# A change to a kernel

A Trainium2 kernel in raw Bass. Each change is traced through the code before it is run; then its result is given, and at the end why.

## The inputs

The reference program's inputs, by name, type and shape:

~~~text
x: float32 [64, 128, 512]
fside_Bx2_0: float32 [64, 2]
condB_angle: float32 [64]
itok_B_0_7: int32 [64]
itok_B_0_2: int32 [64]
itok_B_0_8: int32 [64]
L1_cond_wi: float32 [2048, 512]
L1_cond_wo: float32 [512, 2048]
L1_cond_common_wi_a: float32 [16, 512]
L1_cond_common_wi_b: float32 [2048, 16]
L1_cond_common_wo_a: float32 [16, 2048]
L1_cond_common_wo_b: float32 [512, 16]
L1_cond_experts_wi_a: float32 [8, 16, 512]
L1_cond_experts_wi_b: float32 [8, 2048, 16]
L1_cond_experts_wo_a: float32 [8, 16, 2048]
L1_cond_experts_wo_b: float32 [8, 512, 16]
L2_cond_W1: float32 [512, 128]
L2_cond_b1: float32 [128]
L2_cond_v: float32 [128]
L3_cond_W1: float32 [10, 512, 128]
L3_cond_b1: float32 [10, 128]
L3_cond_W2: float32 [10, 128, 512]
L3_cond_b2: float32 [10, 512]
L3_cond_gamma: float32 [10, 512]
L3_cond_beta: float32 [10, 512]
~~~

## The kernel

This version passes the check below. Parts that the changes do not touch are left out, as marked.

~~~python
import numpy as np
import concourse.bass as bass
from concourse import mybir
from contextlib import ExitStack
T = 128
D = 512
F = 2048
KT = D // 128
FT = F // 128
E, R = 8, 16
NL = 10
A = 128
ALPHA = 2.0
EPS = 1e-5
BIG = 1e30
ACT_UP = 16.0
W_UP = 64.0
PS_DOWN = 1.0 / (ACT_UP * W_UP)
RING = 8
LAG = 6
PARTS = ((0, 0), (0, 1), (1, 0))
RY = (T - 1) / D
RX = (D - 1) / T
GP = 8
NG = 8
Q = GP * GP
HALF = Q // 2
LOADED = 32
TAPS = 3
SW, SS = 76, 32
LEFT = 2 * SS
NS = (D + LEFT) // SS + 1
PADY = 5
ROWS = 144
SLOT = NS * ROWS * SW
SLOTS = 4
RUN = 4 * SW + 44
OFF_MAX = 2 * SW + 39
NT = 3 * NG
XLO, XHI = -float(LEFT), float(D)
YLO, YHI = -float(PADY), float(T)
ALU = mybir.AluOpType
ACT = mybir.ActivationFunctionType
fp32, i32, f16, bf16 = mybir.dt.float32, mybir.dt.int32, mybir.dt.float16, mybir.dt.bfloat16
def build(nc, x, fside, angle, tok_expert, tok_prompt, tok_lang, wi, wo, cwi_a, cwi_b, cwo_a, cwo_b,
          ewi_a, ewi_b, ewo_a, ewo_b, aW1, ab1, av, lW1, lb1, lW2, lb2, lgamma, lbeta, out):
    B = x.shape[0]
    NP = B // 2
    ctx = ExitStack()
    with ctx:
        def sb(name, shape, dt=fp32):
            return ctx.enter_context(nc.sbuf_tensor(name, shape, dt))
        def sem(name):
            return ctx.enter_context(nc.semaphore(name))
        def ap(handle, offset, dims):
            return bass.AP(handle.tensor, offset, dims)
        strips = nc.dram_tensor("strips", (SLOTS, NS, ROWS, SW), fp32).ap()
        ia_dram = nc.dram_tensor("ia_dram", (E, 128, KT * 4 * R), f16).ap()
        ib_dram = nc.dram_tensor("ib_dram", (E, 2, 2, R, F), f16).ap()
        oa_dram = nc.dram_tensor("oa_dram", (E, 128, FT * 2 * R), f16).ap()
        ob_dram = nc.dram_tensor("ob_dram", (E, 4, R, 2 * D), f16).ap()
        frac_dram = nc.dram_tensor("frac_dram", (B, 2 * Q), fp32).ap()
        offs_dram = nc.dram_tensor("offs_dram", (B, Q), i32).ap()
        mask_dram = nc.dram_tensor("mask_dram", (3, T, T), fp32).ap()
        group_dram = nc.dram_tensor("group_dram", (128, B, NT), fp32).ap()
        wiT = sb("wiT", [128, 2, KT, F], f16)
        woT = sb("woT", [128, 2, FT, D], f16)
        N_IA, N_OA = KT * 4 * R, FT * 2 * R
        experts = sb("experts", [128, E * (N_IA + N_OA) + 2 * F + 2 * D], f16)
        cuts_all = np.cumsum([0, E * N_IA, 2 * F, E * N_OA, 2 * D]).tolist()
        ia_all, ib_all, oa_all, ob_all = (experts[:, a:b] for a, b in zip(cuts_all[:-1], cuts_all[1:]))
        cuts_now = np.cumsum([0, 2 * N_IA, F, 2 * N_OA, 2 * D]).tolist()
        ia_now, ib_now, oa_now, ob_now = (experts[:, a:b] for a, b in zip(cuts_now[:-1], cuts_now[1:]))
        ewiaT = ia_now.rearrange("p (k t s c) -> p k t s c", k=2, t=KT, s=2)
        ewibT = ib_now
        ewoaT = oa_now.rearrange("p (k t c) -> p k t c", k=2, t=FT)
        ewobT = ob_now.rearrange("p (s d) -> p s d", s=2)
        aw1 = sb("aw1", [128, KT, A])
        ab1c = sb("ab1c", [A, 1])
        avc = sb("avc", [A, 1])
        vneg = sb("vneg", [A, T])
        lb2_parts = sb("lb2_parts", [96, D], bf16)
        ident = sb("ident", [128, 128])
        prompt_mask = sb("prompt_mask", [T, 3, T])
        is_prefix = sb("is_prefix", [128, B])
        is_postfix = sb("is_postfix", [128, B])
        inv_count = sb("inv_count", [128, B])
        lb1_img = sb("lb1_img", [A, B])
        lang_hot = sb("lang_hot", [128, B])
        lang_row = sb("lang_row", [1, B], i32)
        expert_row = sb("expert_row", [1, B], i32)
        prompt_row = sb("prompt_row", [1, B], i32)
        N_WIN, N_PROD, N_TAPS = 2 * NG * RUN, TAPS * TAPS * D // 2, 2 * TAPS * D
        work = sb("work", [128, N_WIN + N_PROD + N_TAPS])
# ... lines 95 to 110 left out
        hidden = sb("hidden", [128, 4, 2 * T])
        hidden_parts = sb("hidden_parts", [128, 2, RING, 2 * T], f16)
        low_i = sb("low_i", [128, 2 * T], f16)
        low_o = sb("low_o", [128, 2 * T], f16)
        x2 = sb("x2", [T, 2, 2, D])
        xT = sb("xT", [128, 2, KT, T])
# ... lines 117 to 138 left out
        NA = B + 1
# ... lines 140 to 151 left out
        banks = [ctx.enter_context(nc.psum_tensor(f"bank{n}", [128, 512], fp32)) for n in range(8)]
        up_ps = [banks[0], banks[1]]
        down_ps = [banks[2], banks[3]]
        low_ps = banks[4]
        tr_ps = banks[5]
        mid_ps = banks[6]
# ... lines 158 to 201 left out
        down_done = sem("down_done")
        low_o_ps = sem("low_o_ps")
        low_o_hi = sem("low_o_hi")
        low_o_ready = sem("low_o_ready")
        ffn_done = sem("ffn_done")
        x2_ready = sem("x2_ready")
# ... lines 208 to 234 left out
        def ge(eng, s, n):
            if not isinstance(n, int) or n > 0:
                eng.wait_ge(s, n)
        def there(i, first):
            return not isinstance(i, int) or first <= i < NP + first
        room = woT[:, :, :, :].rearrange("p s t d -> p (s t d)").bitcast(fp32)
        st_ewib = room[:, 0:2048].rearrange("p (t e r) -> p t e r", e=E, r=R)
# ... lines 242 to 246 left out
        x2_flat = x2[:, :, :, :].rearrange("p q k d -> p (q k d)")
        parts_flat = hidden_parts[:, :, :, :].rearrange("p s r t -> p (s r t)").bitcast(fp32)
        st_wi = [room[:, 6144:8192], x2_flat]
        st_wo = [parts_flat, x2_flat]
# ... lines 251 to 259 left out
        def load_wi(eng, r):
            eng.dma_start(st_wi[r % 2].rearrange("p (t d) -> p t d", t=4),
                          wi[r * 512:(r + 1) * 512, :].rearrange("(t p) d -> p t d", p=128)).then_inc(wi_in[r % 2], 16)
        def load_wo(eng, r):
            eng.dma_start(st_wo[r % 2].rearrange("p (t f) -> p t f", t=4),
                          wo[:, r * 512:(r + 1) * 512].rearrange("(t p) f -> p t f", p=128)).then_inc(wo_in[r % 2], 16)
# ... lines 266 to 298 left out
        CORR, SMALL = 2, 4
# ... lines 300 to 304 left out
        def _(sp):
# ... lines 306 to 324 left out
            def clear_strips(n):
                flat = strips[n * half:(n + 1) * half].rearrange("k s r c -> (k s r c)").rearrange("(p n) -> p n", p=128)
                for a, b in zip(cuts[:-1], cuts[1:]):
                    sp.dma_start(flat[:, a:b], zeros[:, 0:b - a]).then_inc(strips_zero[n], 16)
            clear_strips(0)
            load_wi(sp, 1)
            def load_strips(a, k, par):
                s = 2 * par + k
                ge(sp, gathered[k], 16 * NG * (a - 1))
                img = x[bass.ds(a * 2 + k, 1)].squeeze(0)
                rows = slice(PADY, PADY + T)
                src = bass.AP(img.tensor, img.offset, [[SS, NS - 5], [D, T], [1, SW]])
                sp.dma_start(strips[s, 2:NS - 3, rows, :], src).then_inc(strips_in[s], 16)
                for n in range(2):
                    before = LEFT - n * SS
                    sp.dma_start(strips[s, n, rows, before:SW], img[:, 0:SW - before]).then_inc(strips_in[s], 16)
                    left = LEFT - n * SS
                    sp.dma_start(strips[s, NS - 3 + n, rows, 0:left], img[:, D - left:D]).then_inc(strips_in[s], 16)
            def load_pix(a, k, par):
                s = 2 * par + k
                ge(sp, win_used, a * 2 + (k - 3))
                sp.dma_start(frac_pix[:, s, :], frac_dram[bass.ds(a * 2 + k, 1), :].broadcast_to([128, 2 * Q])).then_inc(pix_in[s], 16)
                sp.dma_start(offs[:, s, :], offs_dram[bass.ds(a * 2 + k, 1), :]).then_inc(pix_in[s], 16)
                sp.dma_start(group_now[:, s, :], group_dram[:, bass.ds(a * 2 + k, 1), :].squeeze(1)).then_inc(pix_in[s], 16)
            def load_x(a, k, q):
                if isinstance(a, int) and a < 2:
                    ge(sp, x1_ready, a * 2 + (k - 1))
                else:
                    sp.wait_ge(x2_ready, a * 2 + (k - 3))
                sp.dma_start(xs[:, q, k, :], x[bass.ds(a * 2 + k, 1)].squeeze(0)).then_inc(x_in[k], 16)
            def publish_experts():
                sp.wait_ge(ev_dve, splits[at_job[("ewib", 3)] + 1])
                sp.dma_start(ia_dram.rearrange("e p n -> p e n"), ia_all.rearrange("p (e n) -> p e n", e=E)).then_inc(experts_out, 16)
                sp.dma_start(oa_dram.rearrange("e p n -> p e n"), oa_all.rearrange("p (e n) -> p e n", e=E)).then_inc(experts_out, 16)
                for c in range(4):
                    for e in range(E):
                        sp.dma_start(ob_dram[e, c], ob_all[e * R:(e + 1) * R, :]).then_inc(experts_out, 16)
                for c in range(2):
                    for e in range(E):
                        sp.dma_start(ib_dram[e, c].rearrange("s r f -> r s f"),
                                     ib_all[e * R:(e + 1) * R, :].rearrange("p (s f) -> p s f", s=2)).then_inc(experts_out, 16)
                sp.wait_ge(experts_out, 16 * (2 + 6 * E))
            def pick_expert(n):
                return bass.ds(sp.value_load(expert_row[0:1, bass.ds(n, 1)], min_val=0, max_val=E - 1), 1)
            def load_expert_in(a):
                ge(sp, up_done, a * FT)
                for k in range(2):
                    pick = pick_expert(a * 2 + k)
                    sp.dma_start(ewiaT[:, k].rearrange("p t s c -> p (t s c)"), ia_dram[pick].squeeze(0)).then_inc(expert_i_in, 16)
                    sp.dma_start(ewibT[k * 64:(k + 1) * 64, :], ib_dram[pick].squeeze(0).rearrange("c s r f -> (c s r) f")).then_inc(expert_i_in, 16)
            def load_expert_oa(a):
                picks = [pick_expert(a * 2 + k) for k in range(2)]
                ge(sp, down_done, a * FT)
                for k, pick in enumerate(picks):
                    sp.dma_start(ewoaT[:, k].rearrange("p t c -> p (t c)"), oa_dram[pick].squeeze(0)).then_inc(expert_oa_in, 16)
            def load_expert_ob(a):
                picks = [pick_expert(a * 2 + k) for k in range(2)]
                ge(sp, x2_ready, a * 2)
                for k, pick in enumerate(picks):
                    sp.dma_start(ob_now[k * 64:(k + 1) * 64, :], ob_dram[pick].squeeze(0).rearrange("c r d -> (c r) d")).then_inc(expert_ob_in, 16)
            def load_lang(c, k):
                lang = sp.value_load(lang_row[0:1, bass.ds(c * 2 + k, 1)], min_val=0, max_val=NL - 1)
                pick = bass.ds(lang, 1)
                sp.dma_start(lw1[:, k, :, :], lW1[pick].squeeze(0).rearrange("(t p) a -> p t a", p=128)).then_inc(lang_in[k], 16)
                sp.dma_start(lw2[:, k, :], lW2[pick].squeeze(0)).then_inc(lang_in[k], 16)
                sp.dma_start(gamma_b[:, k, :], lgamma[pick, :].broadcast_to([T, D])).then_inc(lang_in[k], 16)
            def load_mask(c, k):
                prompt = sp.value_load(prompt_row[0:1, bass.ds(c * 2 + k, 1)], min_val=0, max_val=2)
                ge(sp, probs_ready, c * 2 + (k - 1))
                sp.dma_start(masked[:, k, :], mask_dram[bass.ds(prompt, 1)].squeeze(0)).then_inc(mask_in[k], 16)
            def store(c, k):
                sp.wait_ge(y_ready, c * 2 + (k + 1))
                sp.dma_start(out[bass.ds(c * 2 + k, 1)].squeeze(0), y[:, k, :]).then_inc(stored[k], 16)
# ... lines 398 to 425 left out
            def body(i, q):
                if there(i, 0):
                    load_expert_oa(i)
                for k in range(2):
                    if there(i, -1):
                        load_x(i + 1, k, 1 - q)
                if there(i, 0):
                    load_expert_ob(i)
                for k in range(2):
                    if there(i, 1):
                        load_mask(i - 1, k)
                for k in range(2):
                    if there(i, 2):
                        store(i - 2, k)
                for k in range(2):
                    if there(i, 1):
                        load_lang(i - 1, k)
                for k in range(2):
                    if there(i, -3):
                        load_strips(i + 3, k, 1 - q)
                        if isinstance(i, int) and i == -1 and k == 1:
                            publish_experts()
                            load_expert_in(0)
                        load_pix(i + 3, k, 1 - q)
                if there(i, -1) and not (isinstance(i, int) and i == -1):
                    load_expert_in(i + 1)
# ... lines 452 to 463 left out
        def _(pool):
# ... lines 465 to 470 left out
            g.memset(low_i[:, :], 0.0).then_inc(consts_ready, 1)
            g.memset(low_o[:, :], 0.0).then_inc(consts_ready, 1)
            g.memset(no_offset[:, :], 0).then_inc(pool_chain, 1)
            g.iota(part_i[:, 0:1], pattern=[[0, 1]], base=0, channel_multiplier=1).then_inc(consts_ready, 1)
# ... lines 475 to 492 left out
            def gather(a, k, par):
# ... lines 494 to 501 left out
                for gi in range(NG):
                    at = gather_now[:, k, gi:gi + 1]
                    g.indirect_dma_start(out=win[:, k, gi, :], out_offset=None, in_=flat,
                                         in_offset=bass.IndirectOffsetOnAxis(at, 0)).then_inc(gathered[k], 16)
            def deviations(c):
                count = [0]
                def link(ins):
                    count[0] += 1
                    ins.then_inc(pool_chain, 1)
                    pool.wait_ge(pool_chain, count[0])
# ... lines 512 to 520 left out
            def add_beta(c, q):
                picks = [bass.ds(pool.value_load(lang_row[0:1, bass.ds(c * 2 + k, 1)], min_val=0, max_val=NL - 1), 1)
                         for k in range(2)]
                for k, pick in enumerate(picks):
                    pool.wait_ge(adapt_read, c * 2 + (k + 1))
                    g.dma_start(x2[:, q, k, :], lbeta[pick, :].broadcast_to([T, D]), accum_op=ALU.add).then_inc(beta_in[k], 16)
            def body(i, q):
                if there(i, 2):
                    add_beta(i - 2, q)
                    deviations(i - 2)
                for k in range(2):
                    if there(i, -2):
                        gather(i + 2, k, q)
# ... lines 534 to 543 left out
        def _(dve):
            v = nc.vector
            chain = [0]
            def link(ins):
                chain[0] += 1
                ins.then_inc(set_chain, 1)
                dve.wait_ge(set_chain, chain[0])
# ... lines 551 to 568 left out
            PI = 3.1415925
# ... lines 570 to 581 left out
            link(v.tensor_scalar(trig[:, 1, :], r, float(np.pi / 2), None, ALU.add))
            link(v.tensor_scalar(step, trig[:, 1, :], PI, float(-2 * np.pi), ALU.is_gt, ALU.mult))
            link(v.tensor_tensor(trig[:, 1, :], trig[:, 1, :], step, ALU.add))
            v.tensor_scalar(trig[:, :, :], trig[:, :, :], PI, -PI, ALU.min, ALU.max).then_inc(set_ready, 1)
# ... lines 586 to 602 left out
            sin, cos = sincos[:, 0, :], sincos[:, 1, :]
            low = trig
            link(v.tensor_scalar(low[:, 0, :], sin, 0.0, None, ALU.max))
            link(v.tensor_scalar(low[:, 1, :], cos, 0.0, None, ALU.min))
            link(v.tensor_tensor(low[:, 0, :], low[:, 1, :], low[:, 0, :], ALU.subtract))
            link(v.tensor_scalar(ang[:, :], sin, 0.0, None, ALU.min))
            link(v.tensor_tensor(low[:, 1, :], low[:, 1, :], ang[:, :], ALU.add))
            link(v.tensor_scalar(low[:, :, :], low[:, :, :], float(GP - 1), None, ALU.mult))
            def floor(value, whole_i, whole, over):
                evacuate_low(1)
                link(v.tensor_copy(whole_i, value))
                link(v.tensor_copy(whole, whole_i))
                link(v.tensor_tensor(over, whole, value, ALU.is_gt))
                link(v.tensor_tensor(whole, whole, over, ALU.subtract))
            xs_flat = xs[:, 1, :, :].rearrange("p k d -> p (k d)")
            x1T_flat = x1T[:, :, :, :].rearrange("p s k t -> p (s k t)").bitcast(fp32)
            M = B * NG
# ... lines 620 to 623 left out
            for ax in range(2):
# ... lines 625 to 629 left out
                link(v.tensor_tensor(pos, pos, other, ALU.subtract if ax == 0 else ALU.add))
                link(v.tensor_tensor(ang[:, 0:B], shift[:, :, ax], low[:, ax, 0:B], ALU.add))
                link(v.tensor_tensor(shape(pos), shape(pos), wide(ang[:, 0:B]), ALU.add))
                rate, mid, lo, hi = (RY, (T - 1) / 2, YLO, YHI) if ax == 0 else (RX, (D - 1) / 2, XLO, XHI)
# ... lines 634 to 657 left out
            for ax in range(2):
# ... lines 659 to 661 left out
                link(v.tensor_tensor(a1, a1, a2, ALU.subtract if ax == 0 else ALU.add))
                link(v.tensor_scalar(a1, a1, low[0:B, ax, B:NA], RY if ax == 0 else RX, ALU.subtract, ALU.mult))
                link(v.tensor_scalar(a1, a1, 0.0, None, ALU.max))
                floor(a1, pix_offs, a2, a3)
# ... lines 666 to 674 left out
            for n in range(2):
                link(v.tensor_copy(lb2_parts[:, :], lb2_stage))
                for m in range(n + 1, 3):
                    rows = slice(32 * m, 32 * m + 32)
                    link(v.tensor_tensor(lb2_stage[rows, :], lb2_stage[rows, :], lb2_parts[rows, :], ALU.subtract))
            v.tensor_copy(lb2_parts[:, :], lb2_stage).then_inc(set_ready, 1)
            evacuate_low(11)
# ... lines 682 to 686 left out
            def add_fractions(a, k, h, par):
                m = slice(h * D // 2, (h + 1) * D // 2)
                if h == 0:
                    dve.wait_ge(pix_in[2 * par + k], (a - par) * 24 + 48)
                for ax in range(2):
                    fg = group_now[:, 2 * par + k, ax * NG:(ax + 1) * NG]
                    fp = frac_pix[:, 2 * par + k, ax * Q + h * HALF:ax * Q + (h + 1) * HALF].rearrange("p (j i) -> p j i", i=GP)
                    v.tensor_tensor(tap_rows[:, ax, 0, m].rearrange("p (j g i) -> p j g i", g=NG, i=GP),
                                    fg.unsqueeze(1).unsqueeze(3).broadcast_to([128, GP // 2, NG, GP]),
                                    fp.unsqueeze(2).broadcast_to([128, GP // 2, NG, GP]),
                                    ALU.add).then_inc(tap_sums, 1)
            for h in range(2):
                add_fractions(0, 0, h, 0)
            def body(i, q, first=True, second=True):
# ... lines 701 to 703 left out
                def link(ins):
                    count[0] += 1
                    ins.then_inc(dve_chain, 1)
                    dve.wait_ge(dve_chain, count[0])
                def take_offsets(k, w=w, par=1 - q):
                    dve.wait_ge(pix_in[2 * par + k], (w - par) * 24 + 48)
                    count[0] += 1
                    v.tensor_copy(offs_now[:, :], offs[:, 2 * par + k, :]).then_inc(dve_chain, 1)
                def load_offsets(h, part):
                    n = LOADED // 2
                    first = h * HALF + part * n
                    v.load(regs[part * n:(part + 1) * n], offs_now[0:1, first:first + n])
                def products(k, h, start, end, w=w):
                    n = w * 2 + k
                    if h == 0 and start == 0:
                        dve.wait_ge(gathered[k], w * (16 * NG) + 16 * NG)
                    for m in range(start, end):
                        j, row = m // GP, m % GP
                        if m == 0:
                            dve.wait_ge(taps_ready, n * 2 + (h + 1))
                        at = v.snap(regs[m], min_val=0, max_val=OFF_MAX)
                        first = win[:, k, :, bass.ds(at, 1)]
                        seen = bass.AP(first.tensor, first.offset, [first.ap[0], [RUN, NG], [SW, TAPS], [1, TAPS]])
                        wx = tap[:, 1, :, h * (GP // 2) + j, :, row].rearrange("p t g -> p g t")
                        last = v.tensor_tensor(prods[:, :, :, j, :, row].rearrange("p a b g -> p g b a"), seen,
                                               wx.unsqueeze(2).broadcast_to([128, NG, TAPS, TAPS]), ALU.mult)
                    if end == HALF and h == 1:
                        last.then_inc(win_used, 1)
                        dve.wait_ge(win_used, n + 1)
                    elif end == HALF:
                        link(last)
                def sums(k, h, then=None):
# ... lines 736 to 746 left out
                        add_fractions(w + 1, 0, h, q)
                    count[0] += 1
                    v.tensor_tensor(warp_sum[:, half], total[:, 0], total[:, 1], ALU.add).then_inc(dve_chain, 1)
                    if then is not None:
                        load_offsets(then, 1)
                    dve.wait_ge(dve_chain, count[0])
                    link(v.tensor_tensor(warp_sum[:, half], warp_sum[:, half], total[:, 2], ALU.add))
                def add_warp(k):
                    link(v.transpose(warped.rearrange("p (w c j) -> p j w c", w=2, j=GP),
                                     warp_sum[:, :].rearrange("p (j w c) -> p j w c", w=2, j=GP)))
                    dve.wait_ge(x_in[k], w * 16 + 16)
                    x1 = xs[:, 1 - q, k, :]
                    v.tensor_tensor(x1, x1, warped, ALU.add).then_inc(x1_ready, 1)
                    dve.wait_ge(x1_ready, w * 2 + (k + 1))
                def residual(k):
                    dve.wait_ge(ffn_done, c * 2 + (k + 1))
                    v.scalar_tensor_tensor(x2[:, 1 - q, k, :], down_ps[k][:, :], PS_DOWN, xs[:, 1 - q, k, :],
                                           ALU.mult, ALU.add).then_inc(x2_ready, 1)
                def low_part(out, ps, high_ready, ready):
                    for k in range(2):
                        cols = slice(k * T, (k + 1) * T)
                        high, low = (out[k * 64 + n * 32:k * 64 + (n + 1) * 32, cols] for n in range(2))
                        dve.wait_ge(high_ready, i * 2 + (k + 1))
                        v.scalar_tensor_tensor(low, ps[k * 64:k * 64 + 32, cols], ALPHA / W_UP, high,
                                               ALU.mult, ALU.subtract).then_inc(ready, 1)
                def hidden_low(g):
                    if not ffn:
                        evacuate_low(4 if g < 7 else len(jobs))
                    else:
                        f = 2 * g
                        dve.wait_ge(hidden_hi, i * FT + (f + 2))
                        v.tensor_tensor(hidden_parts[:, 1, f % RING:f % RING + 2, :], hidden[:, f % 4:f % 4 + 2, :],
                                        hidden_parts[:, 0, f % RING:f % RING + 2, :], ALU.subtract).then_inc(hidden_ready, 1)
                def x1T_low(k):
                    dve.wait_ge(x1T_hi, w * 2 + (k + 1))
                    cols = slice(k * T, (k + 1) * T)
                    v.scalar_tensor_tensor(x1T[:, 1, :, cols], up_ps[k][:, :].rearrange("p (t c) -> p t c", t=KT), ACT_UP,
                                           x1T[:, 0, :, cols], ALU.mult, ALU.subtract).then_inc(x1T_ready, 1)
                def mask_scores(k):
                    n = c * 2 + k
                    now = masked[:, k, :]
                    dve.wait_ge(mask_in[k], c * 16 + 16)
                    dve.wait_ge(score_ps, n + 1)
                    link(v.memset(neg_max[:, k:k + 1], 0.0))
                    v.tensor_tensor_reduce(out=now, in0=mid_ps[:, 0:T], in1=now, scale=1.0, scalar=3e38,
                                           op0=ALU.add, op1=ALU.min, accum_out=neg_max[:, k:k + 1]).then_inc(masked_ready, 1)
                def add_pooled(k):
                    n = c * 2 + k
                    ps, x3 = pool_scale[:, k:k + 1], x2[:, 1 - q, k, :]
                    if k == 0:
                        dve.wait_ge(probs_ready, n + 2)
                        link(v.reciprocal(pool_scale[:, :], row_sum[:, :]))
                        link(v.tensor_tensor(pool_scale[:, :], pool_scale[:, :], inv_count[:, bass.ds(n, 2)], ALU.mult))
                    dve.wait_ge(pooled_ps, n + 1)
                    v.scalar_tensor_tensor(x3, wide_ps[:, :], ps, x3, ALU.mult, ALU.add).then_inc(x3_ready, 1)
                def adapted(k):
                    n = c * 2 + k
                    yk = y[:, k, :]
                    dve.wait_ge(adapt_ps, n + 1)
                    ge(dve, stored[k], c * 16)
                    v.tensor_tensor(yk, wide_ps[:, :], x2[:, 1 - q, k, :], ALU.add).then_inc(adapt_read, 1)
                def statistics(b, k):
                    yk = y[:, k, :]
                    dve.wait_ge(adapt_read, b * 2 + (k + 1))
                    link(v.bn_stats(stats[:, k, :], yk))
                    link(v.bn_aggr(mv[:, k, :], stats[:, k, :]))
                    dve.wait_ge(lang_in[k], b * 48 + 48)
                    link(v.scalar_tensor_tensor(yk, yk, mv[:, k, 0:1], gamma_b[:, k, :], ALU.subtract, ALU.mult))
                def finish(b):
                    dve.wait_ge(scale_ready, b + 1)
                    for k in range(2):
                        dve.wait_ge(beta_in[k], b * 16 + 16)
                        v.scalar_tensor_tensor(y[:, k, :], y[:, k, :], rstd[:, k:k + 1], x2[:, q, k, :],
                                               ALU.mult, ALU.add).then_inc(y_ready, 1)
                def guess_deviations():
                    link(v.tensor_scalar(var_eps[:, :], mv[:, :, 1], EPS, None, ALU.add))
                    link(v.tensor_scalar(guess_i[:, :], var_eps[:, :].bitcast(i32), 1, None, ALU.arith_shift_right))
                    v.tensor_scalar(rstd[:, :].bitcast(i32), guess_i[:, :], -1.0, float(0x5F3759DF), ALU.mult, ALU.add).then_inc(guess_ready, 1)
                dve.sem_clear(dve_chain)
                ahead = there(i, -2)
                if first:
                    if isinstance(i, int) and i == -1:
                        take_offsets(0)
                        dve.wait_ge(dve_chain, count[0])
# ... lines 831 to 835 left out
                    if ffn:
                        low_part(low_i, mid_ps, low_i_hi, low_i_ready)
                    if there(i, 2):
                        statistics(i - 2, 1)
# ... lines 840 to 885 left out
                    adapted(0)
                if warp:
                    if ahead:
                        take_offsets(0, w + 1, q)
                    sums(1, 1, 0 if ahead else None)
                    add_warp(1)
                hidden_low(7)
                if warp:
                    x1T_low(0)
                if tail:
                    adapted(1)
                if warp:
                    x1T_low(1)
                if tail:
                    statistics(c, 0)
                if ahead:
                    products(0, 0, 0, 16, w + 1)
                if ffn:
                    low_part(low_o, low_ps, low_o_hi, low_o_ready)
            for i in range(-1, 3):
                body(i, i % 2)
            body(3, 1, second=False)
            with dve.Fori(2, NP // 2 - 1) as i:
                body(i * 2 - 1, 1, first=False)
                body(i * 2, 0)
                body(i * 2 + 1, 1, second=False)
            body(NP - 3, 1, first=False)
            for i in range(NP - 2, NP + 2):
                body(i, i % 2)
        @block.scalar
        def _(act):
            s = nc.scalar
            act.wait_ge(set_ready, 2)
            s.activation(sincos[:, :, :], trig[:, :, :], ACT.Sin).then_inc(sin_ready, 1)
            tap_rows = taps.rearrange("p (x t m) -> p x t m", x=2, t=TAPS)
            def hat(a, k, h):
                n = a * 2 + k
                before, mid, after = (tap_rows[:, :, t, h * D // 2:(h + 1) * D // 2] for t in range(TAPS))
                act.wait_ge(tap_sums, n * 4 + (h * 2 + 2))
                s.activation(mid, before, ACT.Abs).then_inc(hat_mid, 1)
                s.activation(after, before, ACT.Relu)
                act.wait_ge(hat_mid, n * 2 + (h + 1))
                s.activation(mid, mid, ACT.Identity, scale=-1.0, bias=one[:, 0:1])
                s.activation(before, before, ACT.Relu, scale=-1.0).then_inc(taps_ready, 1)
            hats_after = {15: [(0, 0, 0), (0, 0, 1)], 27: [(0, 1, 0)], 35: [(0, 1, 1)], splits[-1]: [(1, 0, 0)]}
            for n, job in enumerate(jobs):
                dst, src, factor = job_ends(*job)
                act.wait_ge(pe_set, n + 1)
                for high in dst[0] if job[0] == "ewia" else [dst[0]]:
                    last = s.activation(high, src, ACT.Copy, scale=factor)
                last.then_inc(ev_act, 1)
                if job[0] not in plain:
# ... lines 938 to 950 left out
            def body(i, q):
                c, w = i - 1, i + 1
                ffn, tail, warp = there(i, 0), there(i, 1), there(i, -1)
                def copy_T(k, filled):
                    act.wait_ge(filled, c * 2 + (k + 1))
                    s.activation(xT[:, k, :, :].rearrange("p t c -> p (t c)"), tr_ps[:, :], ACT.Copy).then_inc(xT_ready, 1)
                def attend(k):
                    act.wait_ge(att_ps, c * 2 + (k + 1))
                    s.activation(att[:, k, :], mid_ps[:, 0:T], ACT.Tanh, bias=ab1c[:, 0:1]).then_inc(att_ready, 1)
                def exponentials(k):
                    act.wait_ge(masked_ready, c * 2 + (k + 1))
                    s.activation(probs[:, k, :], masked[:, k, :], ACT.Exp, bias=neg_max[:, k:k + 1], scale=-1.0,
                                 accum_out=row_sum[:, k:k + 1]).then_inc(probs_ready, 1)
                def copy_probs(k):
                    act.wait_ge(probsT_ps, c * 2 + (k + 1))
                    s.activation(probsT[:, k, :], mid_ps[:, 0:T], ACT.Copy).then_inc(probsT_ready, 1)
                def adapter_relu(k):
                    act.wait_ge(h_ps, c * 2 + (k + 1))
                    s.activation(hA[:, k, :], mid_ps[:, 0:T], ACT.Relu, bias=lb1_now[:, k:k + 1]).then_inc(h_ready, 1)
                steps = {2: [(copy_T, 0, x2T_ps)], 3: [(copy_T, 1, x2T_ps), (attend, 0)], 4: [(attend, 1)],
                         6: [(exponentials, 0)], 7: [(exponentials, 1)], 8: [(copy_probs, 0)], 9: [(copy_probs, 1)],
                         11: [(copy_T, 0, x3T_ps)], 12: [(copy_T, 1, x3T_ps)],
                         13: [(adapter_relu, 0)], 14: [(adapter_relu, 1)]}
                act.sem_clear(act_chain)
                ge(act, h_ready, c * 2)
                ge(act, adapt_ps, c * 2)
                if tail:
                    s.activation(lb1_now[:, :], lb1_img[:, bass.ds(c * 2, 2)], ACT.Copy).then_inc(act_chain, 1)
                    s.activation(lang_now[:, :, :], lang_hot[0:96, bass.ds(c * 2, 2)].unsqueeze(2).broadcast_to([96, 2, T]),
                                 ACT.Copy).then_inc(lang_ready, 1)
                    act.wait_ge(act_chain, 1)
                def project(out, ps, filled, ready):
                    act.wait_ge(filled, i + 1)
                    for k in range(2):
                        rows, cols = slice(k * 64, k * 64 + 32), slice(k * T, (k + 1) * T)
                        s.activation(out[rows, cols], ps[rows, cols], ACT.Copy, scale=ALPHA / W_UP).then_inc(ready, 1)
                if ffn:
                    project(low_i, mid_ps, low_i_ps, low_i_hi)
                hats = {}
                if warp and not (isinstance(i, int) and i == -1):
                    hats = {5: (i + 1, 0, 1), 8: (i + 1, 1, 0), 11: (i + 1, 1, 1)}
                    if there(i, -2):
                        hats[15] = (i + 2, 0, 0)
                for f in range(FT):
                    if ffn:
                        act.wait_ge(up_done, i * FT + (f + 1))
                        ge(act, hidden_ready, i * (FT // 2) + (f // 2 - 1))
                        s.activation(hidden[:, f % 4, :], up_ps[f % 2][:, 0:2 * T], ACT.Relu, scale=1.0 / W_UP)
                        ge(act, down_done, i * FT + (f - RING + 1))
                        s.activation(hidden_parts[:, 0, f % RING, :], up_ps[f % 2][:, 0:2 * T], ACT.Relu,
                                     scale=1.0 / W_UP).then_inc(hidden_hi, 1)
                    if tail:
                        for step in steps.get(f, []):
                            step[0](*step[1:])
                    if f in hats:
                        hat(*hats[f])
                if warp:
                    for k in range(2):
                        act.wait_ge(x1T_ps, w * 2 + (k + 1))
                        s.activation(x1T[:, 0, :, k * T:(k + 1) * T], up_ps[k][:, :].rearrange("p (t c) -> p t c", t=KT),
                                     ACT.Copy, scale=ACT_UP).then_inc(x1T_hi, 1)
                if ffn:
                    project(low_o, low_ps, low_o_ps, low_o_hi)
            for i in range(-1, 4):
                body(i, i % 2)
            with act.Fori(1, NP // 4 - 1) as i:
                for n in range(4):
                    body(i * 4 + n, n % 2)
            for i in range(NP - 4, NP + 2):
                body(i, i % 2)
        @block.tensor
        def _(pe):
            t = nc.tensor
            def transposes(dst, src, width=128):
                for n in range(4):
                    last = t.transpose(dst[:, n * 128:(n + 1) * 128], src(n), ident[:, :])
                return last
            def tile(n):
                return slice(n * 128, (n + 1) * 128)
            def images(k):
                return slice(k * T, (k + 1) * T)
            pe.wait_ge(consts_ready, 12)
            pe.wait_ge(common_in, 16 * 7)
            for n, (kind, j) in enumerate(jobs):
# ... lines 1035 to 1043 left out
                elif kind == "wi":
# ... lines 1045 to 1049 left out
                    for f in range(4):
                        at = f * D + m * 128
                        t.matmul(b[:, tile(f)], st_wi[r % 2][:, at:at + 128], ident[:, :], is_transpose=True, start=(f == 0), stop=False)
                    last = t.matmul(b[:, :], st_cwia[:, tile(m)], cwibT[r], start=False, stop=True)
                elif kind == "ewia":
# ... lines 1055 to 1062 left out
                elif kind == "ewob":
                    pe.wait_ge(ewib_in, 16 * (FT + KT))
                    last = transposes(b, lambda m: st_ewob[:, m].rearrange("p e r -> p (e r)"))
                elif kind == "ewib":
                    last = transposes(b, lambda m: st_ewib[:, 4 * j + m].rearrange("p e r -> p (e r)"))
                else:
# ... lines 1069 to 1071 left out
                    for m in range(KT):
                        at = m * 512 + f * 128
                        t.matmul(b[:, tile(m)], st_wo[r % 2][:, at:at + 128], ident[:, :], is_transpose=True, start=(m == 0), stop=False)
                    last = t.matmul(b[:, :], st_cwoa[r][:, tile(f)], cwobT, start=False, stop=True)
                last.then_inc(pe_set, 1)
            pe.wait_ge(ev_dve, splits[-1])
            pe.wait_ge(set_ready, 4)
            def body(i, q):
                c, w = i - 1, i + 1
                ffn, tail, warp = there(i, 0), there(i, 1), there(i, -1)
                def x2_T(k):
                    n = c * 2 + k
                    pe.wait_ge(x2_ready, n + 1)
                    ge(pe, xT_ready, c * 4 + k)
                    transposes(tr_ps, lambda m: x2[:, 1 - q, k, tile(m)]).then_inc(x2T_ps, 1)
                def att_in(k):
                    n = c * 2 + k
                    pe.wait_ge(xT_ready, c * 4 + (k + 1))
                    if k == 0:
                        ge(pe, h_ready, n)
                    else:
                        pe.wait_ge(att_ready, n)
                    for m in range(KT):
                        last = t.matmul(mid_ps[:, 0:T], aw1[:, m, :], xT[:, k, m, :], start=(m == 0), stop=(m == KT - 1))
                    last.then_inc(att_ps, 1)
                def scores(k):
                    n = c * 2 + k
                    pe.wait_ge(att_ready, n + 1 if k else n + 2)
                    if k:
                        pe.wait_ge(masked_ready, n)
                    t.matmul(mid_ps[:, 0:T], vneg[:, :], att[:, k, :], start=True, stop=True).then_inc(score_ps, 1)
                def probs_T(k):
                    n = c * 2 + k
                    pe.wait_ge(probs_ready, n + 1)
                    if k:
                        pe.wait_ge(probsT_ready, n)
                    else:
                        pe.wait_ge(masked_ready, n + 2)
                    t.transpose(mid_ps[:, 0:T], probs[:, k, :], ident[:, :]).then_inc(probsT_ps, 1)
                def pooled(k):
                    n = c * 2 + k
                    pe.wait_ge(probsT_ready, n + 1)
                    if k:
                        pe.wait_ge(x3_ready, n)
                    else:
                        ge(pe, adapt_read, n)
                    t.matmul(wide_ps[:, :], probsT[:, k, :], x2[:, 1 - q, k, :], start=True, stop=True).then_inc(pooled_ps, 1)
                def x3_T(k):
                    n = c * 2 + k
                    pe.wait_ge(x3_ready, n + 1)
                    pe.wait_ge(xT_ready, c * 4 + (k + 2))
                    transposes(tr_ps, lambda m: x2[:, 1 - q, k, tile(m)]).then_inc(x3T_ps, 1)
                def adapter_in(k):
                    n = c * 2 + k
                    pe.wait_ge(xT_ready, c * 4 + (k + 3))
                    pe.wait_ge(lang_in[k], c * 48 + 48)
                    if k:
                        pe.wait_ge(h_ready, n)
                    else:
                        pe.wait_ge(probsT_ready, n + 2)
                    for m in range(KT):
                        last = t.matmul(mid_ps[:, 0:T], lw1[:, k, m, :], xT[:, k, m, :], start=(m == 0), stop=(m == KT - 1))
                    last.then_inc(h_ps, 1)
                def adapter_out(k):
                    n = c * 2 + k
                    pe.wait_ge(h_ready, n + 1)
                    if k:
                        pe.wait_ge(adapt_read, n)
                    else:
                        pe.wait_ge(x3_ready, n + 2)
                    t.matmul(wide_ps[:, :], hA[:, k, :], lw2[:, k, :], start=True, stop=False)
                    pe.wait_ge(lang_ready, c + 1)
                    t.matmul(wide_ps[:, :], lang_now[:, k, :], lb2_parts[:, :], start=False, stop=True).then_inc(adapt_ps, 1)
# ... lines 1145 to 1147 left out
                def up_main(f):
                    b = up_ps[f % 2]
                    if f >= 2:
                        pe.wait_ge(hidden_hi, i * FT + (f - 1))
                    for m in range(KT):
                        for ws, xs_ in PARTS:
                            t.matmul(b[:, 0:2 * T], wiT[:, ws, m, tile(f)], x1T[:, xs_, m, :],
                                     start=(m == 0 and ws + xs_ == 0), stop=False)
                def up_low(f):
                    if f == 0:
                        pe.wait_ge(low_i_ready, i * 2 + 2)
                    t.matmul(up_ps[f % 2][:, 0:2 * T], ewibT[:, tile(f)], low_i[:, :], start=False, stop=True).then_inc(up_done, 1)
                def down_low():
                    for k in range(2):
                        pe.wait_ge(low_o_ready, c * 2 + (k + 1))
                        if k == 0:
                            pe.wait_ge(expert_ob_in, c * 32 + 32)
                        for ws in range(2):
                            last = t.matmul(down_ps[k][:, :], low_o[:, images(k)], ewobT[:, ws, :],
                                            start=False, stop=(ws == 1))
                        last.then_inc(ffn_done, 1)
                def down(f):
                    pe.wait_ge(hidden_ready, i * (FT // 2) + (f // 2 + 1))
                    if f == 0:
                        ge(pe, x2_ready, i * 2)
                        pe.wait_ge(expert_oa_in, i * 32 + 32)
                    first, end = (f == 0), (f == FT - 1)
                    for k in range(2):
                        for hs in range(2):
                            low = t.matmul(low_ps[k * 64:k * 64 + 2 * R, images(k)], ewoaT[:, k, f, :], hidden_parts[:, hs, f % RING, k * T:(k + 1) * T],
                                           start=(first and hs == 0), stop=(end and hs == 1))
                    if end:
                        low.then_inc(low_o_ps, 1)
                    for k in range(2):
                        for n, (hs, ws) in enumerate(PARTS):
                            last = t.matmul(down_ps[k][:, :], hidden_parts[:, hs, f % RING, k * T:(k + 1) * T], woT[:, ws, f, :],
                                            start=(first and n == 0), stop=False)
                    last.then_inc(down_done, 1)
                if ffn:
                    pe.wait_ge(x1T_ready, i * 2 + 2)
                    pe.wait_ge(expert_i_in, i * 64 + 64)
                    ge(pe, h_ready, c * 2)
                    for k in range(2):
                        for m in range(KT):
                            for n, (ws, xs_) in enumerate(PARTS):
                                last = t.matmul(mid_ps[k * 64:k * 64 + 2 * R, images(k)], ewiaT[:, k, m, ws, :], x1T[:, xs_, m, k * T:(k + 1) * T],
                                                start=(m + n == 0), stop=(m == KT - 1 and n == 2))
                    last.then_inc(low_i_ps, 1)
                    for f in range(2):
# ... lines 1197 to 1200 left out
                if ffn:
                    up_low(1)
                for f in range(2, FT):
                    if ffn:
                        up_main(f)
# ... lines 1206 to 1211 left out
                def x1_T(k):
                    ge(pe, hidden_hi, w * FT)
                    pe.wait_ge(x1_ready, w * 2 + (k + 1))
                    transposes(up_ps[k], lambda m: xs[:, 1 - q, k, tile(m)]).then_inc(x1T_ps, 1)
                if ffn:
                    for f in range(FT - LAG, FT - LAG + 2):
                        down(f)
                if warp:
# ... lines 1220 to 1222 left out
                if ffn:
                    down(FT - LAG + 2)
                if warp:
                    x1_T(1)
                if ffn:
                    for f in range(FT - LAG + 3, FT):
                        down(f)
            for i in range(-1, 4):
# ... lines 1231 to 1236 left out
_INS = ['x', 'fside_Bx2_0', 'condB_angle', 'itok_B_0_7', 'itok_B_0_2', 'itok_B_0_8', 'L1_cond_wi', 'L1_cond_wo',
# ... lines 1238 to 1241 left out
def kernel(**inputs):
# ... lines 1243 to 1246 left out
    for name in _INS:
        a = np.ascontiguousarray(inputs[name])
        arrays[f"in_{name}_dram"] = a
        args.append(nc.dram_tensor(f"in_{name}_dram", a.shape, mybir.dt.from_np(a.dtype), kind="ExternalInput").ap())
    shape = inputs["x"].shape
    out = nc.dram_tensor("out_0_dram", tuple(shape), fp32, kind="ExternalOutput").ap()
# ... lines 1253 to 1255 left out
~~~

## The check

Each version is built for the chip and then run in the instruction-level simulator with its race detector on. The run must end, and the outputs must be finite and agree with the reference within bounds. A version can fail by a data race, a semaphore race, a deadlock, NaN or inf, wrong values, a read of memory that it has not written, or a refusal by the build. The simulator fills memory that was never written with NaN and refuses most reads of bytes that still belong to an earlier tile. The race detector takes semaphore waits and drains, with what follows from them, as order. Queue order serves between TensorE's matmuls and transposes, except in the row-tile case below; on another engine it does not order a compute instruction's write after an earlier compute instruction's read, whatever the distance. It also counts as data races, when nothing orders them, two engines on one PSUM bank and 32-partition quadrant, reads included; two matmuls from different row tiles of one tiling mode into one bank and quadrant; and two Pool instructions in which different Q7 cores both read or both write the same 16 partitions, the cores being counted from each operand's start partition. A wait on an engine's compute instruction covers its earlier compute instructions. Most reads of SBUF or PSUM bytes last written under another tensor's name are refused, padding included.

## Change 1, to the kernel above

~~~diff
--- before.py
+++ after.py
@@ -69,11 +69,11 @@
         experts = sb("experts", [128, E * (N_IA + N_OA) + 2 * F + 2 * D], f16)
         cuts_all = np.cumsum([0, E * N_IA, 2 * F, E * N_OA, 2 * D]).tolist()
         ia_all, ib_all, oa_all, ob_all = (experts[:, a:b] for a, b in zip(cuts_all[:-1], cuts_all[1:]))
-        cuts_now = np.cumsum([0, 2 * N_IA, F, 2 * N_OA, 2 * D]).tolist()
+        cuts_now = np.cumsum([0, 2 * N_IA, F, 2 * N_OA + 64, 2 * D]).tolist()
         ia_now, ib_now, oa_now, ob_now = (experts[:, a:b] for a, b in zip(cuts_now[:-1], cuts_now[1:]))
         ewiaT = ia_now.rearrange("p (k t s c) -> p k t s c", k=2, t=KT, s=2)
         ewibT = ib_now
-        ewoaT = oa_now.rearrange("p (k t c) -> p k t c", k=2, t=FT)
+        ewoaT = oa_now[:, 0:2 * N_OA].rearrange("p (k t c) -> p k t c", k=2, t=FT)
         ewobT = ob_now.rearrange("p (s d) -> p s d", s=2)
         aw1 = sb("aw1", [128, KT, A])
         ab1c = sb("ab1c", [A, 1])
@@ -1173,9 +1173,10 @@
                         pe.wait_ge(expert_oa_in, i * 32 + 32)
                     first, end = (f == 0), (f == FT - 1)
                     for k in range(2):
+                        at = (k * FT + f) * 2 * R - k * 64
                         for hs in range(2):
-                            low = t.matmul(low_ps[k * 64:k * 64 + 2 * R, images(k)], ewoaT[:, k, f, :], hidden_parts[:, hs, f % RING, k * T:(k + 1) * T],
-                                           start=(first and hs == 0), stop=(end and hs == 1))
+                            low = t.matmul(low_ps[:, images(k)], oa_now[:, at:at + 128], hidden_parts[:, hs, f % RING, k * T:(k + 1) * T],
+                                           start=(first and k + hs == 0), stop=(end and k + hs == 2))
                     if end:
                         low.then_inc(low_o_ps, 1)
                     for k in range(2):
~~~

### Trace

1. The diff, in order.
 - `cuts_now` gains 64 columns in the `oa_now` part of `experts`, so `ob_now` moves up by 64.
 - `ewoaT` is cut to the first `2 * N_OA` columns of `oa_now`.
 - `down(f)` computes `at`. The low matmul takes 128 weight columns from `oa_now`, writes all 128 partitions of `low_ps` (bank 4) in columns `images(k)`, and has new start and stop flags.

2. Sizes. `N_IA` = 4·4·16 = 256 and `N_OA` = 16·2·16 = 512. The old cuts are 0, 512, 2560, 3584, 4608; the new ones are 0, 512, 2560, 3648, 4672. `experts` has 8·768 + 4096 + 1024 = 11264 columns and does not grow. `ewoaT` splits 1024 columns as 2·16·32, and `ob_now` still has 1024, so both rearranges hold.

3. Do the weight columns land on the right rows? `ewoaT[:, k, f, :]` starts at (16k+f)·32.
 - k=0: f=0 reads 0:128, f=7 reads 224:352, f=15 reads 480:608. The wanted 32 columns come first, giving output rows 0:32.
 - k=1: f=0 reads 448:576 with the wanted 512:544 at offset 64, giving rows 64:96. f=7 reads 672:800, wanted 736:768. f=15 reads 928:1056, wanted 992:1024.
 Both placements match the old rows. The largest end, 1056, lies inside 1088.

4. Who wrote `oa_now` columns 1024:1056, read only at k=1, f=15? They are `experts` columns 3584:3616. No per-image load fills them any longer, since `ob_now` now starts at 3648. In setup `ib_all` spans 2048:6144, and `publish_experts` reads all of it, on every group of 16 rows, after `ev_dve` reaches the end of job `("ewib", 3)`. The bytes are therefore written under the name `experts`, with finite fp16 weight parts. The tensor engine waits `pe.wait_ge(ev_dve, splits[-1])` before its bodies, which is at least as late. Neither a missing write nor a race appears.

5. The other extra columns belong to neighbouring f or to the other image. `expert_oa_in, i * 32 + 32` requires both k loads in full. The next `load_expert_oa(a)` waits `down_done, a * FT`, and that increment sits on a later matmul than the low ones. Reads across the k boundary are covered both ways.

6. Does moved `ob_now` (3648:4672) hit live data? It overlaps only old `ib_all`. Queue SP waits `experts_out` at 16·(2 + 6·8) before the body that first loads it. Views of `experts` in left-out lines cannot be judged.

7. Accumulation flags at f=0. k=0, hs=0 has start=True and M=128, so it clears the bits of bank 4 in all four quadrants, then writes columns 0:128. k=0, hs=1 adds. k=1, hs=0 has start=False: columns 128:256 have clear bits and are overwritten; hs=1 adds. The Trainium skill's PSUM page describes exactly this idiom, `first_mm` only on the first matmul with disjoint columns. At f=1..15 no start occurs. Had k=1 kept its own start, k=0's next matmul would have lost a partial sum; the new flag avoids it.

8. Stop: only k=1, hs=1, f=15 meets `k + hs == 2`; columns of k=0 never see one. At k=0, hs=1 the sum is 1. Can the read go wrong? On hardware it should not: the PSUM page gives `last_mm` no observable effect there, and the reads wait for `low_o_ps`, incremented on that last matmul.

9. Do junk rows contaminate results? Rows 32:128 of columns 0:128, and rows 0:64 and 96:128 of columns 128:256, hold finite junk. `project` reads `ps[k*64 : k*64+32, images(k)]`, and `low_part` reads the same rows and columns. Image 0's matmuls never write image 1's columns. `low_o` is zeroed by the Pool memset elsewhere and is not written from junk rows.

10. Bank 4 is now touched in every quadrant from k=0. Before `down(0)` of body i, could the vector engine still be reading rows 64:96? `down(0)` waits `x2_ready, i * 2`. That follows `residual`, which waits `ffn_done`, incremented by `down_low` after `low_o_ready` reached c·2+2. That value comes from both `low_part` reads, each behind its scalar-engine read via `low_o_hi`. For i=0 the setup wait applies. Within a body, reads begin after `low_o_ps`, which follows the last low write. Printed lines show no other user of `low_ps`.

11. Operand legality: 128 fp16 stationary columns, 128 moving columns, output start partition 0, one bank. K remains 128, so no row tiles appear.

12. Weighing: no fault was found. The riskiest access is the padding read at 1024:1056, closed by the `ib_all` setup writes and `ev_dve, splits[-1]`; next is the single start, closed by disjoint columns. The forecast is a pass, with residual doubt over unseen reuse of `experts`.

Verdict before the run: it passes the check (chance of passing: 89 in 100).

### Result

The version passed the check. It also gave the right result on a Trainium2 chip.

## Why change 1 passed

A near version failed with a data race:

~~~text
PsumBankConflict: PSUM bank conflict (core 0): DVE READ(bank4) and the earlier Activation READ(bank4) both use PSUM bank 4, partitions 0-31, and nothing orders them: the earlier instruction is Activation instruction #132 and engine DVE is only synchronized with Activation instructions through #131.
Prior Instruction I-14692 : ACT Activation out=[dt.float16@low_o_set+16512:[[256, 32], [1, 128]]] in=[dt.float32@bank4_set+128:[[512, 32], [1, 128]], 0, 0.03125, 0] func=ActivationFunctionType.Copy  update:S[low_o_hi]++1
[cut]
~~~

From that version to this one (the hunks that bear on the fault; one other is left out):

~~~diff
--- before.py
+++ after.py
@@ -763,10 +763,10 @@
                     v.scalar_tensor_tensor(x2[:, 1 - q, k, :], down_ps[k][:, :], PS_DOWN, xs[:, 1 - q, k, :],
                                            ALU.mult, ALU.add).then_inc(x2_ready, 1)
-                def low_part(out, ps, high_ready, ready, at=(0, 64)):
+                def low_part(out, ps, high_ready, ready):
                     for k in range(2):
                         cols = slice(k * T, (k + 1) * T)
                         high, low = (out[k * 64 + n * 32:k * 64 + (n + 1) * 32, cols] for n in range(2))
                         dve.wait_ge(high_ready, i * 2 + (k + 1))
-                        v.scalar_tensor_tensor(low, ps[at[k]:at[k] + 32, cols], ALPHA / W_UP, high,
+                        v.scalar_tensor_tensor(low, ps[k * 64:k * 64 + 32, cols], ALPHA / W_UP, high,
                                                ALU.mult, ALU.subtract).then_inc(ready, 1)
                 def hidden_low(g):
@@ -902,5 +902,5 @@
                     products(0, 0, 0, 16, w + 1)
                 if ffn:
-                    low_part(low_o, low_ps, low_o_hi, low_o_ready, (0, 0))
+                    low_part(low_o, low_ps, low_o_hi, low_o_ready)
             for i in range(-1, 3):
                 body(i, i % 2)
@@ -980,9 +980,9 @@
                                  ACT.Copy).then_inc(lang_ready, 1)
                     act.wait_ge(act_chain, 1)
-                def project(out, ps, filled, ready, at=(0, 64)):
+                def project(out, ps, filled, ready):
                     act.wait_ge(filled, i + 1)
                     for k in range(2):
                         rows, cols = slice(k * 64, k * 64 + 32), slice(k * T, (k + 1) * T)
-                        s.activation(out[rows, cols], ps[at[k]:at[k] + 32, cols], ACT.Copy, scale=ALPHA / W_UP).then_inc(ready, 1)
+                        s.activation(out[rows, cols], ps[rows, cols], ACT.Copy, scale=ALPHA / W_UP).then_inc(ready, 1)
                 if ffn:
                     project(low_i, mid_ps, low_i_ps, low_i_hi)
@@ -1011,5 +1011,5 @@
                                      ACT.Copy, scale=ACT_UP).then_inc(x1T_hi, 1)
                 if ffn:
-                    project(low_o, low_ps, low_o_ps, low_o_hi, (0, 0))
+                    project(low_o, low_ps, low_o_ps, low_o_hi)
             for i in range(-1, 4):
                 body(i, i % 2)
@@ -1174,5 +1174,5 @@
                     first, end = (f == 0), (f == FT - 1)
                     for k in range(2):
-                        at = (k * FT + f) * 2 * R
+                        at = (k * FT + f) * 2 * R - k * 64
                         for hs in range(2):
                             low = t.matmul(low_ps[:, images(k)], oa_now[:, at:at + 128], hidden_parts[:, hs, f % RING, k * T:(k + 1) * T],
~~~

The easiest break is ScalarE against VectorE on bank 4. `project` reads image 0, then image 1, each with `.then_inc(ready, 1)`. `low_part` waits only `high_ready, i * 2 + (k + 1)`, so VectorE's image 0 read may run during ScalarE's image 1 read. Nothing orders that pair. What keeps it legal is the quadrant: `at = (k * FT + f) * 2 * R - k * 64` puts image 1's wanted 32 columns at offset 64 of the 128, so its result lands on rows 64:96, where `ps[rows, cols]` reads it, while image 0 sits on rows 0:32.

The near version lacks `- k * 64` and reads both images at `at` = (0, 0). Its message names the ScalarE read at `bank4_set+128`, 32 partitions, which is image 1's columns on partitions 0-31. VectorE was synchronized only through #131, one instruction short of #132; the VectorE side is likely the image 0 read of `low_part`.

The deciding rule is that only one engine at a time may access a given bank and 32-partition quadrant, reads included; the message applies it, and the Trainium skill's PSUM page reports the read-read collision on silicon, with different quadrants running clean.

The single start also holds: k=0's first matmul clears the bits of bank 4 in all four quadrants, and k=1 overwrites disjoint columns 128:256.

The trace in hindsight. Step 3 decided it by showing that `- k * 64` returns image 1 to rows 64:96, and step 7 closed the start flag. The gap is in steps 9 and 10: they list the reads and order them against the matmuls, but never test VectorE's image 0 read against ScalarE's image 1 read, the pair that the near version most likely broke. For the simulator, the pass settles step 4's doubt about columns 1024:1056 and step 6's about unseen views of `experts`. Step 6 and the setup part of step 10 rested partly on lines left out.

To carry over. When a matmul is widened over more PSUM partitions or its result rows move, check which 32-partition quadrant each consumer then reads, and test ScalarE's read of one image against VectorE's read of the other, since a wait for one image's count does not cover ScalarE's later read of the next image.
